# A change to a kernel

A Trainium2 kernel in raw Bass. Each change is traced through the code before it is run; then its result is given, and at the end why.

## The inputs

From the reference program:

~~~python
kernel_name = 'mk_recurrent_d1_jaxref_r4_b70172'
_drawn_inputs = setup_inputs
def setup_inputs(seed: int=0):
    np.random.seed(seed)
    _w = jnp.asarray
    def _L0_attn_setup():
        import jax, jax.numpy as jnp
        import numpy as np
        NUM_HEADS = 16
        key = jax.random.key(seed)
        ks = jax.random.split(key, 11)
        B, S, D = (4, 256, 256)
        M = 128
        hd = D // NUM_HEADS
        s = 0.02
        return {'x': jax.random.normal(ks[0], (B, S, D), jnp.float32), 'Wq': jax.random.normal(ks[1], (D, D), jnp.float32) * s, 'bq': jax.random.normal(ks[2], (D,), jnp.float32) * s, 'Wk': jax.random.normal(ks[3], (D, D), jnp.float32) * s, 'bk': jax.random.normal(ks[4], (D,), jnp.float32) * s, 'Wv': jax.random.normal(ks[5], (D, D), jnp.float32) * s, 'bv': jax.random.normal(ks[6], (D,), jnp.float32) * s, 'Wo': jax.random.normal(ks[7], (D, D), jnp.float32) * s, 'bo': jax.random.normal(ks[8], (D,), jnp.float32) * s, 'rel_k': jax.random.normal(ks[9], (2 * M + 1, hd), jnp.float32), 'rel_v': jax.random.normal(ks[10], (2 * M + 1, hd), jnp.float32)}
    _L0_attn_in = _L0_attn_setup()
    def _L0_ffn_setup():
        import jax, jax.numpy as jnp
        import numpy as np
        D = 256
        H = 1024
        E = 8
        B, N = (2, 512)
        key = jax.random.key(seed)
        ks = jax.random.split(key, 5)
        x = jax.random.normal(ks[0], (B, N, D), dtype=jnp.float32)
        W1 = jax.random.normal(ks[1], (E, D, H), dtype=jnp.float32) / np.sqrt(D)
        W2 = jax.random.normal(ks[2], (E, H, D), dtype=jnp.float32) / np.sqrt(H)
        Wg = jax.random.normal(ks[3], (D, E), dtype=jnp.float32) / np.sqrt(D)
        bg = jax.random.normal(ks[4], (E,), dtype=jnp.float32) * 0.01
        return {'x': x, 'W1': W1, 'W2': W2, 'Wg': Wg, 'bg': bg}
    _L0_ffn_in = _L0_ffn_setup()
    _d = {'L0_attn_x': _L0_attn_in['x'], 'L0_attn_Wq': _L0_attn_in['Wq'], 'L0_attn_bq': _L0_attn_in['bq'], 'L0_attn_Wk': _L0_attn_in['Wk'], 'L0_attn_bk': _L0_attn_in['bk'], 'L0_attn_Wv': _L0_attn_in['Wv'], 'L0_attn_bv': _L0_attn_in['bv'], 'L0_attn_Wo': _L0_attn_in['Wo'], 'L0_attn_bo': _L0_attn_in['bo'], 'L0_attn_rel_k': _L0_attn_in['rel_k'], 'L0_attn_rel_v': _L0_attn_in['rel_v'], 'L0_ffn_W1': _L0_ffn_in['W1'], 'L0_ffn_W2': _L0_ffn_in['W2'], 'L0_ffn_Wg': _L0_ffn_in['Wg'], 'L0_ffn_bg': _L0_ffn_in['bg']}
    _x0 = _d['L0_attn_x']
    _d['L0_attn_x'] = jax.random.normal(jax.random.fold_in(jax.random.key(seed), 1), (2, 2048, 256), dtype=_x0.dtype)
    del _x0
    return _d
def setup_inputs(seed=0):
    import zlib
    import numpy as np
    out = dict(_drawn_inputs(seed))
    spreads = {}
    factors = {'L0_attn_Wq': 4.998,
     'L0_attn_bq': 8.0,
     'L0_attn_Wk': 8.0,
     'L0_attn_bk': 64.0,
     'L0_attn_Wv': 8.0,
     'L0_attn_bv': 25.07,
     'L0_attn_bo': 7.984,
     'L0_attn_rel_k': 4.4,
     'L0_ffn_bg': 7.518}
    for name, (base, spread) in spreads.items():
        noise = np.random.default_rng([zlib.crc32(name.encode()), seed]).standard_normal(out[name].shape)
        drawn = base * np.exp(spread * noise) if base else spread * noise
        out[name] = jnp.asarray(drawn.astype(out[name].dtype))
    for name, factor in factors.items():
        out[name] = (out[name] * factor).astype(out[name].dtype)
    return out
~~~

## The kernel

This version passes the check below. Parts that the changes do not touch are left out, as marked.

~~~python
from contextlib import ExitStack
import concourse.bass as bass
from concourse import mybir
F32 = mybir.dt.float32
BF16 = mybir.dt.bfloat16
I32 = mybir.dt.int32
ALU = mybir.AluOpType
ACT = mybir.ActivationFunctionType
AX_X = mybir.AxisListType.X
P = 128
B, S, D = 2, 2048, 256
HEADS, HD = 16, 16
NBH = HEADS * B
NB = S // P
TILES = B * S // P
DC = D // P
M = 128
NE, FF = 8, 1024
FC = FF // P
XT = TILES + NE - 1
RING = 3
OUT_ROWS = (TILES + RING) * P
EPS = 1e-5
SCALE = HD ** -0.5
LOWEST = -3.0e38
TERMS = 3
KTERM = (2, 1, 0, 1, 0, 0)
RUNS = (3, 2, 1)
ROWS = sum(RUNS) * HD
SHIFTS = 6
ALLROWS = ROWS + SHIFTS
BAND = 3 * P
RELS = 2 * M + 1
WIN = 4 * P
NEARW = 2 * M
CH = 4
CW = S // CH
LAG_R = 14
LAG_T = 18
LAG_O = LAG_T + 5
def band_blocks(i):
    return [j for j in (i - 1, i, i + 1) if 0 <= j < NB]
def runs(blocks):
    out = []
    for b in blocks:
        if out and out[-1][0] + out[-1][1] == b:
            out[-1][1] += 1
        else:
            out.append([b, 1])
    return out
def wait(eng, sem, value):
    if not (isinstance(value, int) and value <= 0):
        eng.wait_ge(sem, value)
def chain(eng, sem):
    count = [0]
    def link(ins):
        count[0] += 1
        ins.then_inc(sem, 1)
        eng.wait_ge(sem, count[0])
    return link
def project(nc, io, dram, con, lg_all, pos_i, expert_i):
    CT = 4
    CHUNKS = TILES // CT
    QT = 2 * CT
    PAIRS = CHUNKS // 2
    CTOK = CT * P
    HALF = HEADS // DC
    FIRST, REST = slice(0, QT), slice(QT, TILES)
    STACK_COUNT = 16 * 2 * TERMS
    with ExitStack() as ctx:
        def sb(name, shape, dt):
            return ctx.enter_context(nc.sbuf_tensor(name, shape, dt))
        def sem(name):
            return ctx.enter_context(nc.semaphore(name))
# ... lines 75 to 93 left out
        tp = [ctx.enter_context(nc.psum_tensor(f"tp{i}", [P, 512], F32)) for i in range(2)]
        pq = [ctx.enter_context(nc.psum_tensor(f"pq{i}", [P, 512], F32)) for i in range(2)]
        pv = [ctx.enter_context(nc.psum_tensor(f"pv{i}", [P, 512], F32)) for i in range(2)]
# ... lines 97 to 100 left out
        before = sb("before", [P, P], BF16)
# ... lines 102 to 118 left out
        pr = ctx.enter_context(nc.psum_tensor("pr", [P, 2, TILES * NE], F32))
# ... lines 120 to 152 left out
        def stacks_out(eng, of, c, half):
            tab, which = ((dram["q_terms"], (0, 1, 2)), (dram["k_terms"], (2, 1, 0)))[of]
            for u in (2 * of, 2 * of + 1):
                eng.wait_ge(split_done, c * 4 + u + 1)
                for slot in range(TERMS):
                    dst = tab[HALF * (u % 2):HALF * (u % 2 + 1), slot * HD:(slot + 1) * HD, bass.ds(c * CTOK, CTOK)]
                    eng.dma_start(dst, terms[half][u][:, which[slot], :]).then_inc(stacked[of][half], 16)
        with nc.Block() as block:
# ... lines 161 to 173 left out
                def rows_out(c, half):
                    sp.wait_ge(xn_ready, c * CT + CT)
                    sp.dma_start(xn_v[:, bass.ds(c * CT, CT), :], xn[half][:, :, :]).then_inc(xn_out[half], 16)
# ... lines 177 to 219 left out
            def _(dve):
                v = nc.vector
                def relative_keys():
                    link = chain(dve, rk_link)
                    dve.wait_ge(rk_in, 16)
                    v.tensor_copy(rk_terms[:, 0, :], rkT[:, :]).then_inc(rk_split, 1)
                    dve.wait_ge(rk_split, 1)
                    link(v.tensor_tensor(rkT[:, :], rkT[:, :], rk_terms[:, 0, :], ALU.subtract))
                    v.tensor_copy(rk_terms[:, 1, :], rkT[:, :]).then_inc(rk_split, 1)
                    dve.wait_ge(rk_split, 2)
                    v.tensor_tensor(rk_terms[:, 2, :], rkT[:, :], rk_terms[:, 1, :], ALU.subtract).then_inc(rk_split, 1)
# ... lines 231 to 244 left out
                def inverse(part, tiles):
                    vr, rs, tm = var[:, tiles], rstd[:, tiles], tmp[:, tiles]
                    dve.wait_ge(std_ready, part + 1)
                    link(v.reciprocal(rs, std[:, tiles]))
                    link(v.tensor_tensor(tm, rs, rs, ALU.mult))
                    link(v.tensor_tensor(tm, tm, vr, ALU.mult))
                    link(v.tensor_scalar(tm, tm, -0.5, 1.5, ALU.mult, ALU.add))
                    link(v.tensor_tensor(rs, rs, tm, ALU.mult))
                def normalise(c, half, out_count):
                    wait(dve, tr_mm, c * CT - CT)
                    wait(dve, xn_out[half], out_count)
                    for k in range(CT):
                        t = c * CT + k
                        v.tensor_scalar(xn[half][:, k, :], x_all[:, bass.ds(t, 1), :].rearrange("p t d -> p (t d)"), mean[:, bass.ds(t, 1)],
                                        rstd[:, bass.ds(t, 1)], ALU.subtract, ALU.mult).then_inc(xn_ready, 1)
                def first_rests(c, half):
                    for u in range(4):
                        dve.wait_ge(qk_evac, c * 4 + u + 1)
                        v.tensor_tensor(qf[half][u][:, :], qf[half][u][:, :], terms[half][u][:, 0, :], ALU.subtract).then_inc(rest_ready, 1)
                def third_terms(c, half):
                    for u in range(4):
                        dve.wait_ge(second_ready, c * 4 + u + 1)
                        v.tensor_tensor(terms[half][u][:, 2, :], qf[half][u][:, :], terms[half][u][:, 1, :], ALU.subtract).then_inc(split_done, 1)
                def values(c):
                    for k in range(CT):
                        t = c * CT + k
                        dve.wait_ge(vg_mm, t + 1)
                        v.tensor_tensor(v_all[:, :, bass.ds(t, 1), :].rearrange("p h t d -> p h (t d)"),
                                        pv[k % 2][:, 0:D].rearrange("p (h d) -> p h d", h=HEADS),
                                        bvg[:, 0:D].rearrange("p (h d) -> p h d", h=HEADS), ALU.add)
                        v.tensor_tensor(lg_all[:, bass.ds(t, 1), :].rearrange("p t e -> p (t e)"), pv[k % 2][:, D:D + NE],
                                        bvg[:, D:D + NE], ALU.add).then_inc(vg_evac, 1)
                def products(c, half):
                    first_rests(c, half)
                    third_terms(c, half)
                    values(c)
# ... lines 281 to 300 left out
                def over(ap, shape, axis):
                    return ap.unsqueeze(axis).to_broadcast(shape)
                TE = [P, TILES, NE]
# ... lines 304 to 321 left out
                ET = [P, NE, TILES]
# ... lines 323 to 343 left out
                XE = [P, XT, NE]
# ... lines 345 to 350 left out
                def root(part, tiles):
                    act.wait_ge(var_ready, part + 1)
                    nc.scalar.activation(std[:, tiles], var[:, tiles], ACT.Sqrt).then_inc(std_ready, 1)
                def turn(c, half):
                    wait(act, vg_mm, c * CT - CT)
                    for k in range(CT):
                        act.wait_ge(tr_mm, c * CT + k + 1)
                        nc.scalar.activation(xT[half][:, :, k * P:(k + 1) * P], tp[k % 2][:, 0:D].rearrange("p (c m) -> p c m", c=DC),
                                             ACT.Copy).then_inc(xT_evac, 1)
# ... lines 360 to 369 left out
                def second(c, half, u):
                    act.wait_ge(rest_ready, c * 4 + u + 1)
                    nc.scalar.activation(terms[half][u][:, 1, :], qf[half][u][:, :], ACT.Copy).then_inc(second_ready, 1)
# ... lines 373 to 392 left out
                def turn(c, half):
                    for k in range(CT):
                        pe.wait_ge(xn_ready, c * CT + k + 1)
                        wait(pe, xT_evac, c * CT + k - 1)
                        for d in range(DC):
                            mm = nc.tensor.transpose(tp[k % 2][:, d * P:(d + 1) * P], xn[half][:, k, d * P:(d + 1) * P], con["ident"][:, :])
                        mm.then_inc(tr_mm, 1)
                def queries_keys(c, half):
                    pe.wait_ge(xT_evac, c * CT + CT)
                    for u in range(4):
                        w = wq if u < 2 else wk
                        wait(pe, qk_evac, c * 4 + u - 1)
                        for d in range(DC):
                            mm = nc.tensor.matmul(pq[u % 2][:, :], w[:, d, (u % 2) * P:(u % 2 + 1) * P], xT[half][:, d, :],
                                                  start=(d == 0), stop=(d == DC - 1))
                        mm.then_inc(qk_mm, 1)
                def values(c, half):
                    for k in range(CT):
                        wait(pe, vg_evac, c * CT + k - 1)
                        for d in range(DC):
                            mm = nc.tensor.matmul(pv[k % 2][:, 0:D + NE], xT[half][:, d, k * P:(k + 1) * P], wvg[:, d, :],
                                                  start=(d == 0), stop=(d == DC - 1))
                        mm.then_inc(vg_mm, 1)
# ... lines 416 to 436 left out
def attend(nc, io, dram, con, pos_i, slots_filled, wo, bo, attn):
    with ExitStack() as ctx:
        def sb(name, shape, dt):
            return ctx.enter_context(nc.sbuf_tensor(name, shape, dt))
        def sem(name):
            return ctx.enter_context(nc.semaphore(name))
        def two(name, shape, dt):
            return [sb(f"{name}{i}", shape, dt) for i in range(2)]
# ... lines 445 to 454 left out
        left_sum = sb("left_sum", [P, CH, CH], F32)
# ... lines 456 to 475 left out
        ps1 = [ctx.enter_context(nc.psum_tensor(f"ps1_{i}", [P, 512], F32)) for i in range(2)]
        pst = [ctx.enter_context(nc.psum_tensor(f"pst{i}", [P, 512], F32)) for i in range(2)]
        pout = ctx.enter_context(nc.psum_tensor("pout", [P, 512], F32))
        prel = ctx.enter_context(nc.psum_tensor("prel", [P, 512], F32))
        pband = ctx.enter_context(nc.psum_tensor("pband", [P, 512], F32))
        psmall = ctx.enter_context(nc.psum_tensor("psmall", [P, 512], F32))
        pnear = psmall[:, 0:NEARW]
        const_in = sem("const_in")
        const_set = sem("const_set")
        shift_set = sem("shift_set")
        qf_in = [sem(f"qf_in{i}") for i in range(2)]
        kf_in = [sem(f"kf_in{i}") for i in range(2)]
        back_in = [sem(f"back_in{i}") for i in range(2)]
        v_in = sem("v_in")
        v_built = sem("v_built")
        s1_mm = sem("s1_mm")
        s1_used = sem("s1_used")
        r_mm = sem("r_mm")
        r_evac = sem("r_evac")
        ends_done = sem("ends_done")
        sides_done = sem("sides_done")
        rel_out = [sem(f"rel_out{r}") for r in range(4)]
        rel_in = [[sem(f"rel_in{p}{r}") for r in range(4)] for p in range(2)]
        max_link = sem("max_link")
        rmax_ready = sem("rmax_ready")
        negm_ready = sem("negm_ready")
        shift_link = sem("shift_link")
        shift_ready = sem("shift_ready")
        rows_tp = sem("rows_tp")
        rows_link = sem("rows_link")
        rows_copied = sem("rows_copied")
        band_ready = sem("band_ready")
        prob_out = [sem(f"prob_out{r}") for r in range(4)]
        win_in = [sem(f"win_in{i}") for i in range(2)]
        st_mm = sem("st_mm")
        exp_done = sem("exp_done")
        pv_done = sem("pv_done")
        bandT_mm = sem("bandT_mm")
        bandT_evac = sem("bandT_evac")
        winT_mm = sem("winT_mm")
        winT_evac = sem("winT_evac")
        left_link = sem("left_link")
        left_ready = sem("left_ready")
        left_set = sem("left_set")
        all_pv = sem("all_pv")
        out_evac = sem("out_evac")
        back_mm = sem("back_mm")
        den_ready = sem("den_ready")
        norm_done = sem("norm_done")
        tok_set = sem("tok_set")
        slots_set = sem("slots_set")
        x_copied = sem("x_copied")
        wo_in = sem("wo_in")
        class Step:
            def __init__(self, hb, off):
                self.dn, self.s = divmod(off, NB)
                self.hb = hb
                self.par = self.dn % 2
                self.head = hb + self.dn // 2
                self.n = hb * 2 + self.dn
                self.r, self.g = divmod(self.s, CH)
                self.valid = not isinstance(hb, int) or 0 <= self.n < NBH
            def count(self, per, more):
                return self.sum(2 * per, self.dn * per + more)
            def count2(self, per, more):
                return self.sum(per, self.dn // 2 * per + more)
            def sum(self, per, more):
                return self.hb * per + more if more else (self.hb - 1) * per + per
        def at_start(hb):
            return isinstance(hb, int) and hb == 0
        def at_end(hb):
            return isinstance(hb, int) and hb == HEADS - 1
        def loop(step):
            for hb in range(HEADS):
                for off in range(-NB if at_start(hb) else 0, 2 * NB + (LAG_O if at_end(hb) else 0)):
                    step(hb, off)
        def pieces(j, g, gap_right, gap_left):
            blocks = range(CH * g, CH * g + CH)
            sel = dict(right=[i for i in blocks if i <= j - gap_right], left=[i for i in blocks if i >= j + gap_left])
            return [(kind, (at[0] - CH * g) * P, (at[-1] + 1 - CH * g) * P) for kind, at in sel.items() if at]
        def far_pieces(j, g):
            return pieces(j, g, 2, 2)
        def all_pieces(j, g):
            return pieces(j, g, 0, 1)
        def near_columns(j):
            bl = band_blocks(j)
            return bl[0] * P, (bl[-1] + 1) * P
        CONSTS = 19
        with nc.Block() as block:
            @block.sync
            def _(sp):
                def step(hb, off):
                    if at_start(hb) and off == 1 - NB:
                        sp.dma_start(rv_ends[:, 0, :], io["rel_v"][0, :].partition_broadcast(P)).then_inc(const_in, 16)
                        sp.dma_start(rv_ends[:, 1, :], io["rel_v"][2 * M, :].partition_broadcast(P)).then_inc(const_in, 16)
                        sp.wait_ge(const_set, 1)
                        sp.dma_start(rv_win[:, 0, 0:HD], io["rel_v"][0:M, :]).then_inc(const_in, 16)
                        sp.dma_start(rv_win[:, 1, 0:HD], io["rel_v"][M:2 * M, :]).then_inc(const_in, 16)
                        sp.wait_ge(const_set, CONSTS + 3)
                    if off % NB == 0:
                        x = Step(hb, off + NB)
                        if x.valid:
                            wait(sp, s1_mm, x.count(64, -64))
                            load_stack(q_front[x.par], q_tab, 0, x, qf_in[x.par])
                            load_stack(k_front[x.par], k_tab, 1, x, kf_in[x.par])
                    if off % NB == 2:
                        x = Step(hb, off)
                        if x.valid:
                            wait(sp, st_mm, x.count(64, -64))
                            load_stack(q_back[x.par], q_tab, 0, x, back_in[x.par])
                            load_stack(k_left[x.par], k_tab, 1, x, back_in[x.par])
                            load_stack(k_right[x.par], k_tab, 1, x, back_in[x.par])
                    if off % NB == 4:
                        x = Step(hb, off)
                        if x.valid:
                            wait(sp, all_pv, x.count(1, -1))
                            wait(sp, v_built, x.count(1, 0))
                            sp.dma_start(v_raw, v_tab[x.n]).then_inc(v_in, 16)
                    if hb == 1 and off < TILES:
                        sp.dma_start(dram["x_s"][off * P:(off + 1) * P, 0, :], x_tok[off * P:(off + 1) * P, :]).then_inc(x_copied, 16)
                    if hb == 2 and off == 2:
                        sp.dma_start(wo[:, :, :], io["woT"].rearrange("(c p) n -> p c n", p=P)).then_inc(wo_in, 16)
                        sp.dma_start(bo[:, :], io["bo"].partition_broadcast(P)).then_inc(wo_in, 16)
                    if off % CH != 1:
                        return
                    y = Step(hb, off - 9)
                    if y.valid:
                        sp.wait_ge(band_ready, y.count(16, 4 * y.r + 4))
                        wait(sp, win_in[y.r % 2], y.count(32, 16 * (y.r // 2 + 1) - 32))
                        sp.dma_start(dram["band_p"][y.par, 4 * y.r:4 * y.r + 4].rearrange("s p w -> p s w"),
                                     band[y.par][:, 4 * y.r:4 * y.r + 4, :]).then_inc(prob_out[y.r], 16)
                    x = Step(hb, off + LAG_R - 7)
                    r = x.r
                    if x.valid:
                        sp.wait_ge(rel_out[r], x.count(16, 16))
                        wait(sp, bandT_mm, x.count(16, min(4 * r + 5, NB) - 32))
                        wait(sp, prob_out[r], x.count(16, -16))
                        s0, s1 = 4 * r + (r == 0), 4 * r + 4 - (r == 3)
                        sp.dma_start(band[x.par][:, s0:s1, :], sheared(dram["rel"], x.par, s0, s1 - s0, WIN, WIN - 1, P, BAND)).then_inc(rel_in[x.par][r], 16)
                        if r == 0:
                            sp.dma_start(band[x.par][:, 0, P:BAND], sheared(dram["rel"], x.par, 0, 1, WIN, WIN - 1, 2 * P, BAND - P)[:, 0, :]).then_inc(rel_in[x.par][r], 16)
                        if r == 3:
                            sp.dma_start(band[x.par][:, NB - 1, 0:BAND - P], sheared(dram["rel"], x.par, NB - 1, 1, WIN, WIN - 1, P, BAND - P)[:, 0, :]).then_inc(rel_in[x.par][r], 16)
                    z = Step(hb, off - 13)
                    if z.valid:
                        sp.wait_ge(prob_out[z.r], z.count(16, 16))
                        wait(sp, winT_mm, z.count(16, 4 * z.r + 4 - 8))
                        sp.dma_start(pwin[z.r % 2][:, :, :], sheared(dram["band_p"], z.par, 4 * z.r, 4, BAND, BAND + 1, 0, NEARW)).then_inc(win_in[z.r % 2], 16)
                    x = Step(hb, off + LAG_R - 3)
                    r = x.r
                    if x.valid:
                        sp.wait_ge(sides_done, x.count(4, r + 1))
                        wait(sp, rel_in[x.par][r], x.count2(32 if r in (0, 3) else 16, 0))
                        sp.dma_start(dram["rel"][x.par, 4 * r:4 * r + 4].rearrange("s p w -> p s w"), rel[r % 2][:, :, :]).then_inc(rel_out[r], 16)
                q_tab, k_tab, v_tab = dram["q_terms"], dram["k_terms"], dram["v"]
                x_tok = io["x"].rearrange("b s d -> (b s) d")
                xn_v = dram["xn"].rearrange("(t p) d -> p t d", p=P)
                def load_stack(stack, t, of_keys, x, loaded):
                    row = 0
                    for n in RUNS:
                        first = (TERMS - n) * HD if of_keys else 0
                        sp.dma_start(stack[row:row + n * HD, :], t[x.head, first:first + n * HD, x.par * S:(x.par + 1) * S]).then_inc(loaded, 16)
                        row += n * HD
                def sheared(t, par, s, count, width, step_p, first, length):
                    return bass.AP(tensor=t.tensor, offset=t.offset + (par * NB + s) * P * width + first,
                                   ap=[[step_p, P], [P * width, count], [1, length]])
                loop(step)
                sp.wait_ge(x_copied, 16 * TILES)
                sp.wait_ge(wo_in, 32)
            @block.gpsimd
            def _(pool):
                pool.memset(rv_win[:, :, :], 0.0).then_inc(const_set, 1)
                pool.memset(zero[:, :, :], 0.0).then_inc(const_set, 1)
                pool.memset(part[:, :, :, :], LOWEST).then_inc(const_set, 1)
                for p in range(2):
                    pool.memset(rel_ends[p][:, :, :], 0.0).then_inc(const_set, 1)
                    pool.memset(shb[p][:, :, :], 0.0).then_inc(const_set, 1)
                    pool.memset(rel[p][:, :, 0:1], 0.0).then_inc(const_set, 1)
                    pool.memset(band[p][:, 0, 0:P], 0.0).then_inc(const_set, 1)
                    pool.memset(band[p][:, NB - 1, BAND - P:BAND], 0.0).then_inc(const_set, 1)
                    for v in (v_far[0][p], v_far[1][p]):
                        pool.memset(v[:, :, HD:HD + 1], 1.0)
                        pool.memset(v[:, :, HD + 1:32], 0.0).then_inc(const_set, 1)
                pool.memset(left_mask[:, :], 1.0).then_inc(const_set, 1)
                pool.memset(neg_scale[:, :], -SCALE).then_inc(const_set, 1)
                pool.wait_ge(const_set, CONSTS)
                pool.affine_select(out=left_mask[:, :], in_=left_mask[:, :], compare_op=ALU.is_gt, fill=0.0, base=0,
                                   pattern=[[-1, P]], channel_multiplier=1).then_inc(const_set, 1)
                pool.wait_ge(const_in, 16 * 4)
                nc.gpsimd.tensor_tensor(rv_win[:, :, 0:HD], rv_win[:, :, 0:HD], rv_ends[:, :, :], ALU.subtract).then_inc(const_set, 1)
                pool.wait_ge(const_set, CONSTS + 2)
                nc.gpsimd.tensor_tensor(rv_win[0:1, 0, 0:HD], rv_ends[0:1, 0, :], rv_ends[0:1, 1, :], ALU.subtract).then_inc(const_set, 1)
                pool.wait_ge(const_set, CONSTS + 3)
                zero_sides = zero[:, :, :].unsqueeze(3).to_broadcast([P, CH, 2, M - 1])
                def copied(dst, src):
                    return nc.gpsimd.tensor_tensor(dst, src, zero[:, :, :], ALU.add)
                def step(hb, off):
                    t = Step(hb, off - LAG_T)
                    if t.g == 0 and t.valid:
                        pool.wait_ge(win_in[t.r % 2], t.count(32, 16 * (t.r // 2 + 1)))
                        nc.gpsimd.tensor_copy(pwin[t.r % 2][:, :, 0], left_sum[:, t.r, :]).then_inc(left_set, 1)
                    l = Step(hb, off - 6)
                    if l.g == CH - 1 and l.valid:
                        pool.wait_ge(band_ready, l.count(16, 4 * l.r + 4))
                        wait(pool, left_set, l.count(4, l.r - 3))
                        k = l.count(28, 7 * l.r)
                        own = band[l.par][:, 4 * l.r:4 * l.r + 4, P:2 * P]
                        nc.gpsimd.tensor_tensor(left[:, :, :], own, left_mask[:, :].unsqueeze(1).to_broadcast([P, CH, P]), ALU.mult).then_inc(left_link, 1)
                        for h in range(6):
                            n = P >> (h + 1)
                            pool.wait_ge(left_link, k + h + 1)
                            nc.gpsimd.tensor_tensor(left[:, :, 0:n], left[:, :, 0:n], left[:, :, n:2 * n], ALU.add).then_inc(left_link, 1)
                        pool.wait_ge(left_link, k + 7)
                        nc.gpsimd.tensor_tensor(left_sum[:, l.r, :], left[:, :, 0], left[:, :, 1], ALU.add).then_inc(left_ready, 1)
                    q = Step(hb, off - 6)
                    if off % CH == 2 and q.valid:
                        pool.wait_ge(rows_tp, q.count(4, q.r + 1))
                        if q.r == 0:
                            wait(pool, st_mm, q.count(64, -64))
                        window = Step(hb, off - LAG_T)
                        if window.valid:
                            pool.wait_ge(left_set, window.count(4, window.r + 1))
                        sums = Step(hb, off - 8)
                        if sums.valid:
                            pool.wait_ge(left_ready, sums.count(4, sums.r + 1))
                        sides = Step(hb, off + LAG_R - 4)
                        pool.wait_ge(sides_done, sides.count(4, sides.r + 1) if sides.valid else NBH * 4)
                        if off % NB == 10:
                            pool.wait_ge(v_built, q.count(1, 1))
                        if hb == 0:
                            pool.wait_ge(slots_set, 16)
                        rows = q_back[q.par][ROWS:ALLROWS, q.r * CW:(q.r + 1) * CW].rearrange("p (g b c) -> p b g c", g=CH, b=P // 32)
                        for b in range(P // 32):
                            if b > 0:
                                pool.wait_ge(rows_link, q.count(12, 3 * q.r + b))
                            ins = nc.gpsimd.tensor_copy(rows[:, b], shT[32 * b:32 * b + SHIFTS, :, :])
                            ins.then_inc(rows_link if b < P // 32 - 1 else rows_copied, 1)
                        pool.wait_ge(rows_copied, q.count(4, q.r + 1))
                    y = Step(hb, off - 4)
                    if off % CH == 0 and y.valid:
                        g = y.count(4, y.r)
                        k = y.count(20, 5 * y.r)
                        four = slice(4 * y.r, 4 * y.r + 4)
                        t = shb[y.r % 2][:, :, 0:SHIFTS].rearrange("p g (k t) -> p g k t", k=2)
                        pool.wait_ge(rmax_ready, g + 1)
                        wait(pool, rows_tp, y.count(4, y.r - 1))
                        nc.gpsimd.tensor_tensor(sh[:, :, :], rel_ends[y.par][:, four, 0:2],
                                                rmax[y.par][:, four].unsqueeze(2).to_broadcast([P, CH, 2]), ALU.subtract).then_inc(shift_link, 1)
                        pool.wait_ge(shift_link, k + 1)
                        copied(t[:, :, :, 0], sh[:, :, :]).then_inc(shift_link, 1)
                        pool.wait_ge(shift_link, k + 2)
                        nc.gpsimd.tensor_tensor(sh[:, :, :], sh[:, :, :], t[:, :, :, 0], ALU.subtract).then_inc(shift_link, 1)
                        pool.wait_ge(shift_link, k + 3)
                        copied(t[:, :, :, 1], sh[:, :, :]).then_inc(shift_link, 1)
                        pool.wait_ge(shift_link, k + 4)
                        nc.gpsimd.tensor_tensor(sh[:, :, :], sh[:, :, :], t[:, :, :, 1], ALU.subtract).then_inc(shift_link, 1)
                        pool.wait_ge(shift_link, k + 5)
                        copied(t[:, :, :, 2], sh[:, :, :]).then_inc(shift_ready, 1)
                        wait(pool, band_ready, y.count(16, 4 * y.r + 4 - 32))
                        nc.gpsimd.tensor_tensor(negm[y.par][:, four], rmax[y.par][:, four], neg_scale[:, 0:1].to_broadcast([P, CH]),
                                                ALU.mult).then_inc(negm_ready, 1)
                    x = Step(hb, off + LAG_R - 3)
                    if off % CH == 1 and x.valid:
                        pool.wait_ge(r_evac, x.count(16, 4 * x.r + 4))
                        ends = rel[x.r % 2][:, :, M:M + RELS:RELS - 1]
                        copied(rel_ends[x.par][:, 4 * x.r:4 * x.r + 4, 0:2], ends).then_inc(ends_done, 1)
                        sides = rel[x.r % 2][:, :, :].rearrange("p g (b w) -> p g b w", w=M)[:, :, 0:4:3, 1:M]
                        nc.gpsimd.tensor_tensor(sides, ends.unsqueeze(3).to_broadcast([P, CH, 2, M - 1]), zero_sides, ALU.add).then_inc(sides_done, 1)
                    z = Step(hb, off)
                    if off % NB == 9 and z.valid:
                        pool.wait_ge(v_in, z.count(16, 16))
                        wait(pool, all_pv, z.count(1, -1))
                        for k in range(2):
                            ins = nc.gpsimd.tensor_tensor(v_far[k][z.par][:, :, 0:HD], v_raw,
                                                          rv_ends[:, k, :].unsqueeze(1).to_broadcast([P, NB, HD]), ALU.add)
                        ins.then_inc(v_built, 1)
                    if at_start(hb) and off == 0:
                        pool.iota(empty[:, :, 0].rearrange("p (a r) -> p a r", r=RING), pattern=[[0, XT // RING], [P, RING]], base=TILES * P,
                                  channel_multiplier=1).then_inc(tok_set, 1)
                        pool.iota(empty[:, :, 1], pattern=[[0, XT]], base=0, channel_multiplier=0).then_inc(tok_set, 1)
                        for k in range(2):
                            pool.iota(tok_i[:, :, k], pattern=[[P, TILES]], base=0, channel_multiplier=1).then_inc(tok_set, 1)
                        pool.wait_ge(tok_set, 4)
                        pool.dma_start(dram["slots"].rearrange("(p t) k -> p t k", p=P), empty[:, :, :]).then_inc(slots_set, 16)
                    first = 2 * NB + 3
                    if at_end(hb) and first <= off < first + TILES // 2:
                        if off == first:
                            pool.wait_ge(slots_set, 16)
                        for k in range(2):
                            i = 2 * (off - first) + k
                            pool.indirect_dma_start(out=dram["slots"][:, :], out_offset=bass.IndirectOffsetOnAxis(ap=pos_i[:, i:i + 1], axis=0),
                                                    in_=tok_i[:, i, :], in_offset=None).then_inc(slots_filled, 16)
                loop(step)
            @block.tensor
            def _(pe):
                def step(hb, off):
                    a = Step(hb, off)
                    t = Step(hb, off - LAG_T)
                    x = Step(hb, off + LAG_R)
                    w = Step(hb, off - LAG_T - 1)
                    o = Step(hb, off - LAG_O)
                    ended = Step(hb, off - LAG_T - 2)
                    def turn_back():
                        pe.wait_ge(out_evac, o.count(1, 1))
                        wait(pe, norm_done, o.count(1, 0))
                        wait(pe, r_evac, x.count(16, x.s + 1) if x.valid else NBH * 16)
                        for r in range(CH):
                            mm = nc.tensor.transpose(prel[:, r * P:(r + 1) * P], pwin_T[:, 0, S - CW + r * P:S - CW + (r + 1) * P], con["ident"][:, :])
                        mm.then_inc(back_mm, 1)
                    def weighted(g, c0, c1, values, probs, first=False):
                        return nc.tensor.matmul(pout[32 * g:32 * g + 32, c0:c1], values, probs, start=first, stop=False, skip_group_check=True)
                    def near_values(b):
                        for g in range(CH):
                            mm = weighted(g, 0, CW, rv_win[:, b, :], pwin_T[:, b, g * CW:(g + 1) * CW])
                        return mm
                    def turn_band():
                        bl = band_blocks(t.s)
                        pe.wait_ge(band_ready, t.count(16, bl[-1] + 1))
                        wait(pe, bandT_evac, t.count(16, t.s))
                        for i in bl:
                            b = t.s - i + 1
                            mm = nc.tensor.transpose(pband[:, (i - t.s + 1) * P:(i - t.s + 2) * P], band[t.par][:, i, b * P:(b + 1) * P], con["ident"][:, :])
                        mm.then_inc(bandT_mm, 1)
                    def key_values():
                        if w.s == 0:
                            pe.wait_ge(v_built, w.count(1, 1))
                            wait(pe, out_evac, w.count(1, 0))
                        pe.wait_ge(exp_done, w.count(64, 4 * w.s + 4))
                        pe.wait_ge(bandT_evac, w.count(16, w.s + 1))
                        values = dict(right=v_far[1][w.par], left=v_far[0][w.par])
                        for nth in range(2):
                            for g in range(CH):
                                ps = all_pieces(w.s, g)
                                if nth < len(ps):
                                    kind, c0, c1 = ps[nth]
                                    mm = weighted(g, c0, c1, values[kind][:, w.s, :], probs_T[w.s % 2][:, g * CW + c0:g * CW + c1],
                                                  first=(w.s == 0 and nth == 0))
                        mm.then_inc(pv_done, 1)
                    if t.valid and t.s == 0:
                        if at_start(hb) and t.n == 0:
                            pe.wait_ge(shift_set, 8)
                            pe.wait_ge(const_set, CONSTS + 3)
                        pe.wait_ge(back_in[t.par], t.count2(144, 144))
                        pe.wait_ge(rows_copied, t.count(4, 3))
                    for u in range(CH):
                        if a.valid:
                            if a.s == 0 and u == 0:
                                pe.wait_ge(qf_in[a.par], a.count2(48, 48))
                                pe.wait_ge(kf_in[a.par], a.count2(48, 48))
                            wait(pe, s1_used, a.count(64, 4 * a.s + u - 1))
                            nc.tensor.matmul(ps1[u % 2][:, :], q_front[a.par][:, a.s * P:(a.s + 1) * P], k_front[a.par][:, u * CW:(u + 1) * CW],
                                             start=True, stop=True).then_inc(s1_mm, 1)
                        if t.valid:
                            wait(pe, exp_done, t.count(64, 4 * t.s + u - 1))
                            if t.s == 0 and u == CH - 1:
                                pe.wait_ge(rows_copied, t.count(4, 4))
                            for kind, c0, c1 in far_pieces(t.s, u):
                                k = dict(right=k_right, left=k_left)[kind][t.par]
                                mm = nc.tensor.matmul(pst[u % 2][:, c0:c1], k[:, t.s * P:(t.s + 1) * P], q_back[t.par][:, u * CW + c0:u * CW + c1],
                                                      start=True, stop=True)
                            mm.then_inc(st_mm, 1)
                        if u == 0 and x.valid:
                            if x.s == 0:
                                pe.wait_ge(qf_in[x.par], x.count2(48, 48))
                            wait(pe, r_evac, x.count(16, x.s))
                            if t.s == LAG_O - LAG_T:
                                wait(pe, norm_done, t.count(1, 0))
                            nc.tensor.matmul(prel[:, 0:RELS], q_front[x.par][:, x.s * P:(x.s + 1) * P], con["rel_k"][:, :], start=True, stop=True).then_inc(r_mm, 1)
                        if u == (2 if w.s == 0 else 1) and w.valid:
                            key_values()
                        if u == 2 and t.valid:
                            turn_band()
                        if u == CH - 1 and w.s == NB - 1 and w.valid:
                            pe.wait_ge(winT_evac, w.count(16, 16))
                            near_values(0)
                            near_values(1).then_inc(all_pv, 1)
                        if u == 2 and o.s == NB - 1 and o.valid:
                            turn_back()
                    if t.valid:
                        if t.g == 0:
                            pe.wait_ge(left_set, t.count(4, t.r + 1))
                        wait(pe, winT_evac, t.count(16, t.s))
                        for b in range(2):
                            mm = nc.tensor.transpose(pnear[:, b * P:(b + 1) * P], pwin[t.r % 2][:, t.g, b * P:(b + 1) * P], con["ident"][:, :])
                        mm.then_inc(winT_mm, 1)
                loop(step)
            @block.vector
            def _(dve):
                for p in range(2):
                    nc.vector.memset(k_left[p][ROWS:ALLROWS, :], 0.0).then_inc(shift_set, 1)
                    nc.vector.memset(k_right[p][ROWS:ALLROWS, :], 1.0).then_inc(shift_set, 1)
                dve.wait_ge(shift_set, 4)
                for p in range(2):
                    nc.vector.memset(k_left[p][ROWS:ROWS + 3, :], 1.0).then_inc(shift_set, 1)
                    nc.vector.memset(k_right[p][ROWS:ROWS + 3, :], 0.0).then_inc(shift_set, 1)
                dve.wait_ge(const_set, CONSTS + 3)
                def step(hb, off):
                    a = Step(hb, off)
                    i = a.s
                    w = Step(hb, off - LAG_T - 1)
                    last = Step(hb, off - 1)
                    shifted = Step(hb, off - 5)
                    four = slice(4 * last.r, 4 * last.r + 4)
                    links = last.count(8, 2 * last.r)
                    def piece_maxima():
                        dve.wait_ge(s1_used, last.count(64, 16 * last.r + 16))
                        nc.vector.tensor_reduce(lm[:, :, :], part[:, four, :, :], AX_X, ALU.max).then_inc(max_link, 1)
                    def add_relative():
                        dve.wait_ge(max_link, links + 1)
                        dve.wait_ge(ends_done, last.count(4, last.r + 1))
                        nc.vector.tensor_tensor(lm[:, :, :], lm[:, :, :], rel_ends[last.par][:, four, :], ALU.add).then_inc(max_link, 1)
                    def row_maxima():
                        dve.wait_ge(max_link, links + 2)
                        wait(dve, negm_ready, last.count(4, last.r + 1 - 8))
                        nc.vector.tensor_reduce(rmax[last.par][:, four], lm[:, :, :], AX_X, ALU.max).then_inc(rmax_ready, 1)
                    maxima = (piece_maxima, add_relative, row_maxima)
                    def shift_rows():
                        dve.wait_ge(shift_ready, shifted.count(4, shifted.r + 1))
                        wait(dve, rows_copied, shifted.count(4, shifted.r))
                        nc.vector.transpose(shT[:, :, :].rearrange("p g k -> p (g k)"), shb[shifted.r % 2][:, :, :].rearrange("p g k -> p (g k)")).then_inc(rows_tp, 1)
                    def window():
                        dve.wait_ge(winT_mm, w.count(16, w.s + 1))
                        if w.s == 0:
# ... lines 899 to 946 left out
                    def finished():
                        act.wait_ge(all_pv, ended.count(1, 1))
                        nc.scalar.activation(outT, pout[:, :], ACT.Copy).then_inc(out_evac, 1)
                    def near_keys():
                        c0, c1 = near_columns(t.s)
                        b0 = (t.s - 1) * P
                        act.wait_ge(bandT_mm, t.count(16, t.s + 1))
                        nc.scalar.activation(probs_T[t.s % 2][:, c0:c1], pband[:, c0 - b0:c1 - b0], ACT.Copy).then_inc(bandT_evac, 1)
                    def relative():
                        act.wait_ge(r_mm, x.count(16, x.s + 1))
                        if x.g == 0:
                            before = Step(hb, off + LAG_R - 8)
                            wait(act, rel_out[before.r], before.count(16, 16) if before.valid else 0)
                            wait(act, ends_done, x.count(4, x.r - 1))
                        nc.scalar.activation(rel[x.r % 2][:, x.g, M:M + RELS], prel[:, 0:RELS], ACT.Copy).then_inc(r_evac, 1)
# ... lines 962 to 983 left out
def experts(nc, io, dram, con, attn, expert_i, slots_filled, slots, wo, bo, out):
    SG, SR = 2, 4
    with ExitStack() as ctx:
        def sb(name, shape, dt):
            return ctx.enter_context(nc.sbuf_tensor(name, shape, dt))
        def sem(name):
            return ctx.enter_context(nc.semaphore(name))
        def two(name, shape, dt):
            return [sb(f"{name}{i}", shape, dt) for i in range(2)]
        def ring(name, shape, dt):
            return [sb(f"{name}{i}", shape, dt) for i in range(RING)]
# ... lines 995 to 1005 left out
        px = ctx.enter_context(nc.psum_tensor("px", [P, 512], F32))
        ph = [ctx.enter_context(nc.psum_tensor(f"ph{i}", [P, 512], F32)) for i in range(2)]
        pt = [ctx.enter_context(nc.psum_tensor(f"pt{i}", [P, 512], F32)) for i in range(2)]
        py = ctx.enter_context(nc.psum_tensor("py", [P, 512], F32))
# ... lines 1010 to 1033 left out
        def token_tile(t):
            return attn[:, :, :, :].rearrange("p (h b) i d -> p h b i d", b=B)[:, :, t // NB, t % NB, :]
        def heads(ap):
            return ap.rearrange("p (h d) -> p h d", h=HEADS)
        def rows_of(table, T, k):
            return bass.IndirectOffsetOnAxis(ap=slots[:, T, k:k + 1], axis=0)
        def landed(T):
            return 16 * (T // RING + 1)
        with nc.Block() as block:
            @block.sync
            def _(sp):
                for e in range(NE):
                    sp.dma_start(w1[:, e], io["w1"][e].rearrange("(c p) f -> p c f", p=P)).then_inc(w1_in, 16)
                for e in range(NE):
                    sp.dma_start(w2[:, e], io["w2"][e].rearrange("(c p) d -> p c d", p=P)).then_inc(w2_in, 16)
            @block.gpsimd
            def _(pool):
                def fetch_x(T):
                    if T < XT:
                        wait(pool, x_tp, T - RING + 1)
                        pool.indirect_dma_start(out=xs[T % RING][:, :], out_offset=None, in_=dram["xn"][:, :],
                                                in_offset=rows_of(dram["xn"], T, 1)).then_inc(xs_in[T % RING], 16)
                def fetch_x_s(T):
                    if T < XT:
                        wait(pool, out_done[T % RING], landed(T) - 16)
                        pool.indirect_dma_start(out=xg[T % RING][:, :, :].rearrange("p k d -> p (k d)"), out_offset=None,
                                                in_=dram["x_s"].rearrange("t k d -> t (k d)"),
                                                in_offset=rows_of(dram["x_s"], T, 1)).then_inc(xg_in[T % RING], 16)
                def put(T):
                    pool.wait_ge(res_ready, T + 1)
                    pool.indirect_dma_start(out=out[:, :], out_offset=rows_of(out, T, 0), in_=xg[T % RING][:, 0, :],
                                            in_offset=None).then_inc(out_done[T % RING], 16)
# ... lines 1066 to 1086 left out
                def turn_attn(t, h):
                    pe.wait_ge(at_ready, t + 1)
                    wait(pe, a_evac, t - 1)
                    for d in range(DC):
                        mm = nc.tensor.transpose(pa[h][:, d * P:(d + 1) * P], at[h][:, d * P:(d + 1) * P], con["ident"][:, :])
                    mm.then_inc(a_tp, 1)
                def project_out(t, h):
                    pe.wait_ge(a_evac, t + 1)
                    wait(pe, s_ready, t - 1)
                    for d in range(DC):
                        mm = nc.tensor.matmul(po[h][:, 0:D], aT[h][:, d, :], wo[:, d, :], start=(d == 0), stop=(d == DC - 1))
                    mm.then_inc(o_mm, 1)
# ... lines 1099 to 1103 left out
                def turn_x(T):
                    pe.wait_ge(xs_in[T % RING], landed(T))
                    wait(pe, x_evac, T)
                    for d in range(DC):
                        mm = nc.tensor.transpose(px[:, d * P:(d + 1) * P], xs[T % RING][:, d * P:(d + 1) * P], con["ident"][:, :])
                    mm.then_inc(x_tp, 1)
                def hidden(T, e, half):
                    if half == 0:
                        pe.wait_ge(x_evac, T + 1)
                    wait(pe, gelu_done, T * 2 + half - 1)
                    for d in range(DC):
                        mm = nc.tensor.matmul(ph[half][:, :], xsT[T % 2][:, d, :], w1[:, e, d, half * 512:(half + 1) * 512],
                                              start=(d == 0), stop=(d == DC - 1))
                    mm.then_inc(h_mm, 1)
                def turn_hidden(T, half):
                    pe.wait_ge(gelu_done, T * 2 + (half + 1))
                    wait(pe, hT_evac, T * 2 + half - 1)
                    for k in range(4):
                        j = half * 4 + k
                        mm = nc.tensor.transpose(pt[half][:, k * P:(k + 1) * P], hid[T % 2][:, j * P:(j + 1) * P], con["ident"][:, :])
                    mm.then_inc(h_tp, 1)
                def output(T, e):
                    wait(pe, y_used, T)
                    for j in range(FC):
                        if j % 4 == 0:
                            pe.wait_ge(hT_evac, T * 2 + (j // 4 + 1))
                        mm = nc.tensor.matmul(py[:, 0:D], hT[T % 2][:, j, :], w2[:, e, j, :], start=(j == 0), stop=(j == FC - 1))
                    mm.then_inc(y_mm, 1)
# ... lines 1132 to 1153 left out
                def turn_attn(t, h):
                    wait(act, o_mm, t - 1)
                    act.wait_ge(a_tp, t + 1)
                    nc.scalar.activation(aT[h][:, :, :], pa[h][:, 0:D].rearrange("p (c m) -> p c m", c=DC), ACT.Copy).then_inc(a_evac, 1)
                for t in range(TILES):
                    turn_attn(t, t % 2)
                def hidden(T):
                    for half in range(2):
                        act.wait_ge(h_mm, T * 2 + half + 1)
                        wait(act, h_tp, T * 2 + half - 3)
                        nc.scalar.activation(hid[T % 2][:, half * 512:(half + 1) * 512], ph[half][:, :], ACT.Gelu_apprx_tanh).then_inc(gelu_done, 1)
                def tanh(T):
                    act.wait_ge(y_mm, T + 1)
                    wait(act, res_ready, T - 1)
                    nc.scalar.activation(gate[T % 2][:, :], py[:, 0:D], ACT.Tanh, scale=0.5).then_inc(tanh_done, 1)
# ... lines 1169 to 1175 left out
                def gather(t, h):
                    wait(dve, a_tp, t - 1)
                    nc.vector.tensor_copy(heads(at[h][:, :]), token_tile(t)).then_inc(at_ready, 1)
                def add_bias(t, h):
                    g = t // SG
                    dve.wait_ge(o_mm, t + 1)
                    if t % SG == 0:
                        wait(dve, s_out[g % SR], 16 * (g // SR))
                    nc.vector.tensor_tensor(s_rows[g % SR][:, t % SG, :], po[h][:, 0:D], bo[:, :], ALU.add).then_inc(s_ready, 1)
# ... lines 1185 to 1191 left out
                def turn_x(T):
                    if T < XT:
                        dve.wait_ge(x_tp, T + 1)
                        wait(dve, h_mm, T * 2 - 2)
                        nc.vector.tensor_copy(xsT[T % 2][:, :, :], px[:, 0:D].rearrange("p (c m) -> p c m", c=DC)).then_inc(x_evac, 1)
                def turn_hidden(T):
                    for half in range(2):
                        dve.wait_ge(h_tp, T * 2 + (half + 1))
                        wait(dve, y_mm, T - 1)
                        nc.vector.tensor_copy(hT[T % 2][:, half * 4:(half + 1) * 4, :], pt[half][:, :].rearrange("p (c m) -> p c m", c=4)).then_inc(hT_evac, 1)
                def finish(T):
                    g, r = gate[T % 2], T % RING
                    dve.wait_ge(tanh_done, T + 1)
                    nc.vector.scalar_tensor_tensor(g[:, :], g[:, :], 1.0, py[:, 0:D], ALU.add, ALU.mult).then_inc(y_used, 1)
                    dve.wait_ge(y_used, T + 1)
                    dve.wait_ge(xg_in[r], landed(T))
                    nc.vector.scalar_tensor_tensor(g[:, :], g[:, :], 0.5, xg[r][:, 1, :], ALU.mult, ALU.mult).then_inc(gated, 1)
                    dve.wait_ge(gated, T + 1)
                    nc.vector.tensor_tensor(xg[r][:, 0, :], g[:, :], xg[r][:, 0, :], ALU.add).then_inc(res_ready, 1)
# ... lines 1211 to 1218 left out
def build(nc, io, out):
    def scratch(name, shape, dt):
        return nc.dram_tensor(name, shape, dt, kind="Internal").ap()
# ... lines 1222 to 1231 left out
    with ExitStack() as ctx:
        def sb(name, shape, dt):
            return ctx.enter_context(nc.sbuf_tensor(name, shape, dt))
# ... lines 1235 to 1237 left out
        with ExitStack() as early:
            lg_all = early.enter_context(nc.sbuf_tensor("lg_all", [P, TILES, NE], F32))
# ... lines 1240 to 1244 left out
        slots_filled = ctx.enter_context(nc.semaphore("slots_filled"))
        attend(nc, io, dram, con, pos_i, slots_filled, wo, bo, attn)
        experts(nc, io, dram, con, attn, expert_i, slots_filled, slots, wo, bo, out)
_INS = ["x", "wqT", "wkT", "wvT", "wg", "bq", "bk", "bv", "bg", "rel_kT", "rel_v", "woT", "bo", "w1", "w2"]
def kernel(**inputs):
# ... lines 1250 to 1263 left out
    for name in _INS:
        arr = _np.ascontiguousarray(host[name])
        arrays[f"in_{name}_dram"] = arr
        io[name] = nc.dram_tensor(f"in_{name}_dram", arr.shape, _mybir.dt.from_np(arr.dtype), kind="ExternalInput").ap()
    out = nc.dram_tensor("out_dram", (OUT_ROWS, D), F32, kind="ExternalOutput").ap()
# ... lines 1269 to 1272 left out
~~~

## The check

Each version is built for the chip and then run in the instruction-level simulator with its race detector on. The run must end, and the outputs must be finite and agree with the reference within bounds. A version can fail by a data race, a semaphore race, a deadlock, NaN or inf, wrong values, a read of memory that it has not written, or a refusal by the build. The simulator fills memory that was never written with NaN and refuses most reads of bytes that still belong to an earlier tile.

## Change 1, to the kernel above

~~~diff
--- before.py
+++ after.py
@@ -674,10 +674,11 @@
                     if t.g == 0 and t.valid:
                         pool.wait_ge(win_in[t.r % 2], t.count(32, 16 * (t.r // 2 + 1)))
                         nc.gpsimd.tensor_copy(pwin[t.r % 2][:, :, 0], left_sum[:, t.r, :]).then_inc(left_set, 1)
-                    l = Step(hb, off - 6)
+                    l = Step(hb, off - 8)
                     if l.g == CH - 1 and l.valid:
                         pool.wait_ge(band_ready, l.count(16, 4 * l.r + 4))
                         wait(pool, left_set, l.count(4, l.r - 3))
+                        wait(pool, left_ready, l.count(4, l.r))
                         k = l.count(28, 7 * l.r)
                         own = band[l.par][:, 4 * l.r:4 * l.r + 4, P:2 * P]
                         nc.gpsimd.tensor_tensor(left[:, :, :], own, left_mask[:, :].unsqueeze(1).to_broadcast([P, CH, P]), ALU.mult).then_inc(left_link, 1)
@@ -695,7 +696,7 @@
                         window = Step(hb, off - LAG_T)
                         if window.valid:
                             pool.wait_ge(left_set, window.count(4, window.r + 1))
-                        sums = Step(hb, off - 8)
+                        sums = Step(hb, off - 11)
                         if sums.valid:
                             pool.wait_ge(left_ready, sums.count(4, sums.r + 1))
                         sides = Step(hb, off + LAG_R - 4)
~~~

### Trace

1. The diff, in order.
- `l` moves from `off - 6` to `off - 8`: the left-sum block (reads `band`, writes `left`, `left_sum`) runs at off % 4 == 3 instead of 1.
- Added: `wait(pool, left_ready, l.count(4, l.r))` before the first write of `left`.
- `sums` moves from `off - 8` to `off - 11`, inside the `q.valid` block at off % 4 == 2.
- No shape, bank or allocation changes.

2. Timing for head n, group r, with off counted from that head's start. The sum of group r was issued at 4r+9 and is now at 4r+11. The window copy that reads `left_sum[:, t.r, :]` stays at 4r+18. The `sums` wait was at 4r+10. Now `off - 11` = 4r+3 gives off = 4r+14, which asks for r+1 in this head. It lies after the sum and before the copy.

3. Can the new waits deadlock? At hb=0, r=0, `count(4, 0)` is `sum(8, 0)` = (0-1)*8+8 = 0, so it is skipped. For r=1 it is 1, posted four steps earlier. For hb=1, dn=0, r=0 it is 8, all of the earlier groups. Every target is produced earlier in Pool's own stream. `band_ready` is awaited later than before. No cycle arises.

4. Is `left` overwritten while the previous final add reads it? The previous group's `sums` wait now comes at 4r+14, before the next block at 4r+15, and the added wait covers it as well. Closed, also at the end of the kernel.

5. Is `left_sum[r]` overwritten before its copy? The next head's sum is at 16+4r+11 = 4r+27, the copy at 4r+18. `wait(pool, left_set, l.count(4, l.r - 3))` asks for 4(n+1)+r-3 = 4n+r+1, exactly that copy. Closed.

6. Is `band` reloaded under the later read? The reload for n+2 follows `rel_out`, which follows `sides_done` from Pool at 32+4r-11 = 4r+21. That is after the read at 4r+11, whose completion was awaited through `left_link`. Closed.

7. Middle head: every group has `q.valid` at its `sums` step, so the copy's read is covered. The last head is hb=15, dn=1, where offs add 16. `q.valid` needs off-6 < 32, so the last `sums` wait is at off 34. It covers r=1 (16+4+14). Group 2 would need 38 and group 3 would need 42, and both are skipped.

8. Group 2: the sum is at off 35, and the added wait at off 39 asks for all of groups 0..2. The copy at off 42 is covered.

9. Group 3: the sum is at off 39, the copy at off 46. No later `l` block exists, and the x, y, q and z blocks are invalid. Only `win_in[1]` stands directly before the copy. Does it carry the order indirectly? Its DMA, issued at SP off 41, waits for `prob_out[3]` and for `winT_mm` at 4*3+4-8 = 8 in this head. Transposes t.s=0..7 end at PE off 41, and the newest Pool event they await is `left_set` for group 1, whose copy is issued at Pool off 38. That is before the sum at off 39. The `prob_out` side reaches `band_ready`, with no printed link to this final add. The copy at off 42 is not awaited by this chain.

10. How did the old code cover the same group? Its `sums` step at off 38 was skipped too. But its sum was at off 37, ahead of the group-1 copy at off 38. Completion of that copy requires all Q7 cores to finish it, and each core works in sequence. So `left_set`, `winT_mm` and `win_in` carried the order. Moving the sum to 39 passes it across that copy and removes the chain.

11. What remains is the final `tensor_tensor(left_sum[:, l.r, :], ...)` and the `tensor_copy` reading those bytes, both on Pool, with no completion wait between. The Trainium skill's GPSIMD reference says consecutive Pool instructions are no barrier between cores. It describes the stale read for partitions of another core, and here each core reads its own, so silicon values may be right. A checker that demands completion would still report it. The kernel awaits every other link of this chain through `left_link`. The indirect DMAs at offs 35..50 add no wait after `slots_set`. Parts of step and window are left out, so an unseen link is possible.

12. The forecast is a data race on `left_sum[:, 3, :]` in the last head. Deadlock and wrong values are much less likely, since steps 3 to 6 close. The doubt is whether same-engine Pool order satisfies the detector.

Verdict before the run: it fails with a data race (chance of passing: 23 in 100).

### Result

The version failed with a data race.

~~~text
RaceCondition: Single-core race (core 0)
READ(left_sum) without proper synchronization with prior op WRITE(left_sum) which is Pool instruction #2980, but this READ is only synchronized with Pool instructions through #2979.
Prior Instruction I-11330 :  PL TensorTensor wait:S[left_link]>=896 out=[dt.float32@left_sum_set+12:[[16, 128], [1, 4]]] in=[dt.float32@left_set:[[512, 128], [128, 4]], dt.float32@left_set+1:[[512, 128], [128, 4]]] op=AluOpType.add  update:S[left_ready]++1
Current Instruction I-11376 :  PL TensorCopy wait:S[win_in1]>=1024 out=[dt.float32@pwin1_set:[[1024, 128], [256, 4]]] in=[dt.float32@left_sum_set+12:[[16, 128], [1, 4]]]  update:S[left_set]++1
~~~

## Trying a fix

Step 9 found this fault: write #2980 is the last head's group 3 final add (`left_sum` offset 12, posting `left_ready`), and the TensorCopy reading it into `pwin1` waits only for `win_in1` >= 1024. Awaiting the group's own `left_ready` count before the copy supplies the missing completion.

~~~diff
--- before.py
+++ after.py
@@ -674,4 +674,5 @@
                     if t.g == 0 and t.valid:
                         pool.wait_ge(win_in[t.r % 2], t.count(32, 16 * (t.r // 2 + 1)))
+                        pool.wait_ge(left_ready, t.count(4, t.r + 1))
                         nc.gpsimd.tensor_copy(pwin[t.r % 2][:, :, 0], left_sum[:, t.r, :]).then_inc(left_set, 1)
                     l = Step(hb, off - 8)
~~~

For the last copy `t.count(4, 4)` is 15*8 + 4 + 4 = 128, the final count of `left_ready`. Each sum is issued seven steps before its copy, so Pool cannot block itself. The next group's increment may precede the new wait, but it is ordered after the counted one by the wait that the change added. No buffer or count changes. The remaining risk is a second race in the left-out lines, which this one hid. Chance of passing: 93 in 100.

The patched version passed the check.

The passing run confirms that awaiting the add's own completion closes the race, and no second fault showed; the patched version was not run on a chip. It cures the fault and keeps both moves of the change. Only the last head's group 3 needed the wait. Elsewhere it repeats order that the `sums` wait or the next sum's added wait already gives. What it gives up is Pool going on to that copy before the add has completed.

## Why change 1 failed

The rule, from the message: a Pool read needs a completion wait or an explicit drain that reaches the Pool write. Before the change the group 1 copy, issued after the add, carried that order through `winT_mm` and the window load.

On a chip harm is unlikely (not run). Both operands start at partition 0, and the GPSIMD page has each core finish its share before the next instruction, warning only about partitions another core wrote.

The trace in hindsight. Steps 7 to 10 decided it: the last `sums` wait at off 34, the add at 39, the chain ending in the copy at 38, and the old add at 37. The result settles two doubts: same-engine Pool order does not satisfy the detector, and no left-out line of `step` or `window` orders this read. Step 11 left the second open as a possible unseen link. The likely-right values on silicon in step 11 remain not run.

To carry over. When a step-scheduled instruction is moved later in a software pipeline, recount the last head, where guards such as `q.valid` drop waits, and check whether an indirect chain ends in a same-engine instruction that the moved one now passes.
